# A change to a kernel

A Trainium2 kernel in Tile for eight cores. Each change is traced through the code before it is run; then its result is given, and at the end why.

## The inputs

From the reference program:

~~~python
kernel_name = 'mk_seq_postln_d1_jaxref_r4_c571bc'
~~~

The reference program's inputs, by name, type and shape, before any split over the cores:

~~~text
L0_attn_x: bfloat16 [2, 2048, 256]
L0_attn_w_qkv: bfloat16 [256, 16, 192]
L0_attn_b_qkv: bfloat16 [16, 192]
L0_attn_w_out: bfloat16 [16, 64, 256]
L0_attn_b_out: bfloat16 [256]
L0_ffn_w1_w: bfloat16 [1024, 256]
L0_ffn_w1_s: bfloat16 [1024]
L0_ffn_w2_w: bfloat16 [1024, 256]
L0_ffn_w2_s: bfloat16 [1024]
L0_ffn_h1_w: bfloat16 [1024, 1024]
L0_ffn_h1_s: bfloat16 [1024]
L0_ffn_h2_w: bfloat16 [1024, 1024]
L0_ffn_h2_s: bfloat16 [1024]
L0_ffn_w3_w: bfloat16 [256, 1024]
L0_ffn_w3_s: bfloat16 [256]
~~~

## The kernel

This version passes the check below.

~~~python
import collections
import contextlib
import math
import ml_dtypes
import numpy as np
import concourse.bass as bass
from concourse import mybir
from concourse.masks import make_identity
BF = mybir.dt.bfloat16
F32 = mybir.dt.float32
ACT = mybir.ActivationFunctionType
OP = mybir.AluOpType
PSUM = bass.MemoryType.PSUM
G8 = [list(range(8))]
S, DM, H, DH = 2048, 256, 16, 64
QT = 512
NC = S // QT
LIM = 30.0
QSCALE = 1.0 / math.sqrt(192.0)
EPS = 1e-5
def input_shard_spec():
    return {
        "L0_ffn_w1_w": (("core_a", "core_b", "hbm"), None),
        "L0_ffn_w2_w": (("core_a", "core_b", "hbm"), None),
        "L0_ffn_h1_w": (("core_a", "core_b", "hbm"), None),
        "L0_ffn_h2_w": (("core_a", "core_b", "hbm"), None),
        "L0_ffn_w3_w": (None, ("core_a", "core_b", "hbm")),
    }
GROUPS = ((0, 4), (4, 8), (12, 8), (20, 2))
def _bf(a):
    return np.asarray(a, dtype=np.float32).astype(ml_dtypes.bfloat16)
def _rope_tables():
    inv = 1.0 / 10000.0 ** (np.arange(0, DH, 2, dtype=np.float64) / DH)
    fr = np.outer(inv, np.arange(S, dtype=np.float64))
    cos = np.tile(np.cos(fr), (4, 1))
    sin = np.tile(np.sin(fr), (4, 1))
    t = np.stack([cos, sin], axis=1).reshape(128, 2, NC, QT).transpose(0, 2, 1, 3)
    return _bf(np.ascontiguousarray(t))
def _slopes():
    start = 2.0 ** (-(2.0 ** (-(math.log2(H) - 3))))
    return np.array([start * start**i for i in range(H)], dtype=np.float64) * 8.0
def _alibi_rows():
    slopes = _slopes()
    pos = np.arange(S)
    lo, hi = (pos % 128).astype(np.float64), (pos // 128 * 128).astype(np.float64)
    one = np.ones(S)
    t = np.zeros((8, 8, 4, 2, S), dtype=np.float64)
    for core in range(8):
        for h in range(4):
            sl = slopes[4 * h + core % 4]
            s1 = float(_bf([sl])[0])
            s2 = float(_bf([sl - s1])[0])
            for j, s in enumerate((s1, s2)):
                t[core, 4 * j + 0, h] = [s * one, hi]
                t[core, 4 * j + 1, h] = [s * one, lo]
                t[core, 4 * j + 2, h] = [-hi, s * one]
                t[core, 4 * j + 3, h] = [-lo, s * one]
    return _bf(t)
def _rotation():
    t = np.zeros((128, 128))
    for m in range(128):
        t[m ^ 32, m] = 1.0 if m & 32 else -1.0
    return _bf(t)
def _decay_tables():
    slopes = _slopes()
    p = np.arange(128)
    ev = np.ones((8, 128, 16, 2), dtype=np.float64)
    fq = np.zeros((8, 128, 4), dtype=np.float64)
    for core in range(8):
        s2, s3 = slopes[8 + core % 4], slopes[12 + core % 4]
        for kb in range(16):
            if kb < 12:
                ev[core, :, kb, 0] = np.exp(s2 * (128 * (kb - 12) + p))
            ev[core, :, kb, 1] = np.exp(s3 * (128 * (kb - 12) + p) - 10.0)
        for i in range(4):
            fq[core, :, i] = np.exp(-s2 * (128 * i + p))
    fq = np.where(fq < 1e-37, 0.0, fq)
    ev = np.where(ev < 1e-37, 0.0, ev)
    return _bf(ev.reshape(8, 128, 32)), fq.astype(np.float32)
REACH = (1, 2, 5, 16)
assert all(
    math.exp(2 * LIM - s * (128 * r + 1)) / (1 - math.exp(-s)) < 2.0**-24
    for r, s in zip(REACH[:3], _slopes()[3:12:4])
)
def kernel(tc, ins, outs):
    nc = tc.nc
    out = outs[0]
    x, wqkv, bqkv = ins["L0_attn_x"], ins["L0_attn_w_qkv"], ins["L0_attn_b_qkv"]
    rope_d = nc.inline_tensor(_rope_tables(), name="ropetab")
    alibi_d = nc.inline_tensor(_alibi_rows(), name="alibitab")
    rot_d = nc.inline_tensor(_rotation(), name="rottab")
    ev_t, fq_t = _decay_tables()
    ev_d = nc.inline_tensor(ev_t, name="evtab")
    fq_d = nc.inline_tensor(fq_t, name="fqtab")
    P = tc.tile_pool
    stack = contextlib.ExitStack()
    cst = stack.enter_context(P(name="const", bufs=1))
    wk = stack.enter_context(P(name="work", bufs=2))
    attstack = contextlib.ExitStack()
    att = attstack.enter_context(P(name="att", bufs=1))
    att2 = attstack.enter_context(P(name="att2", bufs=2))
    pp = attstack.enter_context(P(name="probs", bufs=4))
    vps = attstack.enter_context(P(name="vps", bufs=1))
    w = xb = rope = QK = V = wqk = None
    xsrc = x[:].rearrange("b (c t p) d -> b c p t d", c=NC, p=128)
    def load_w():
        nonlocal w
        w = att.tile([128, 2, 4, 192], BF, name="w")
        wsrc = wqkv[:].rearrange("(k p) (h g) f -> g k p h f", p=128, g=4)
        for k in range(2):
            nc.sync.dma_start(out=w[:, k], in_=wsrc[bass.ds(group, 1), k].squeeze(0))
    def load_x(chunks=range(NC)):
        nonlocal xb, rope, QK, V, wqk
        if 0 in chunks:
            xb = [att.tile([128, 4, DM], BF, name=f"xb{c}") for c in range(NC)]
            rope = att.tile([128, NC, 2, QT], BF, name="rope")
            QK = att.tile([128, 2, NC, 2, QT], BF, name="QK")
        for c in chunks:
            nc.sync.dma_start(out=xb[c][:], in_=xsrc[bass.ds(batch, 1), c].squeeze(0))
            (nc.scalar if c < 2 else nc.gpsimd).dma_start(out=rope[:, c], in_=rope_d[:, c])
        if NC - 1 not in chunks:
            return
        V = att.tile([128, 16, 4, 65], BF, name="V")
        nc.gpsimd.memset(V[:, :, :, 64:65], 1.0)
        wqk = att.tile([128, 2, 4, 4, 32], BF, name="wqk")
    def load_wqk():
        for k in range(2):
            nc.vector.tensor_copy(wqk[:, k], w[:, k, :, 0:128].rearrange("p h (s d) -> p s h d", d=32))
    pid = nc.partition_id()
    batch, group = pid // 4, pid % 4
    load_x(range(1))
    load_w()
    bsrc = bqkv[:].rearrange("(h g) f -> g h f", g=4)[bass.ds(group, 1)].squeeze(0)
    bqk = cst.tile([4, 4, 32], BF, name="bqk")
    nc.scalar.dma_start(out=bqk[:], in_=bsrc[:, 0:128].rearrange("h (s d) -> s h d", d=32))
    bqn = cst.tile([4, 2, 64], BF, name="bqn")
    for a in range(2):
        nc.scalar.dma_start(
            out=bqn[2 * a : 2 * a + 2],
            in_=bsrc[:, 64 * a : 64 * a + 64].rearrange("(p j) e -> p j e", j=2),
        )
    bvr = cst.tile([2, 2, 64], BF, name="bvr")
    nc.scalar.dma_start(out=bvr[:], in_=bsrc[:, 128:192].rearrange("(p j) d -> p j d", j=2))
    ident = cst.tile([128, 128], BF, name="ident")
    make_identity(nc, ident[:])
    nones = att.tile([128, 2, 128], BF, name="nones")
    nc.gpsimd.memset(nones[:], 0.0)
    for h in range(4):
        nc.gpsimd.memset(nones[32 * h : 32 * h + 32, 0, 32 * h : 32 * h + 32], 7.125)
        nc.gpsimd.memset(nones[32 * h : 32 * h + 32, 1, 32 * h : 32 * h + 32], 0.037109375)
    warm = att.tile([128, 256], BF, name="warm")
    nc.vector.memset(warm[:], 0.0)
    nones64 = att.tile([128, 2, 128], BF, name="nones64")
    nc.gpsimd.memset(nones64[:], 0.0)
    for j in range(2):
        nc.gpsimd.memset(nones64[64 * j : 64 * j + 64, 0, 64 * j : 64 * j + 64], 7.125)
        nc.gpsimd.memset(nones64[64 * j : 64 * j + 64, 1, 64 * j : 64 * j + 64], 0.037109375)
    mask = att.tile([128, 128], BF, name="mask")
    nc.gpsimd.memset(mask[:], 0.0)
    nc.gpsimd.affine_select(
        mask[:], mask[:], pattern=[[1, 128]], base=0, channel_multiplier=-1, compare_op=OP.is_ge, fill=-30000.0
    )
    ones = cst.tile([128, 1], BF, name="ones")
    nc.gpsimd.memset(ones[:], 1.0)
    nhalf = cst.tile([128, 1], F32, name="nhalf")
    nc.gpsimd.memset(nhalf[:], -0.5)
    load_x(range(1, NC))
    rotm = att.tile([128, 128], BF, name="rotm")
    nc.scalar.dma_start(out=rotm[:], in_=rot_d[:])
    wn = att.tile([128, 2, 2, 2, 128], BF, name="wn")
    for k in range(2):
        nc.vector.tensor_copy(
            wn[:, k].rearrange("p a r (j e) -> p a r j e", j=2),
            w[:, k, :, 0:128].rearrange("p (r j) (a e) -> p a r j e", j=2, a=2),
        )
    load_wqk()
    AUG = att.tile([128, 2, 2, QT], BF, name="AUG")
    asrc = alibi_d[bass.ds(pid, 1)].squeeze(0).rearrange("r (p j) s t -> j r p s t", j=2)
    for j in range(2):
        for p in range(2):
            nc.sync.dma_start(out=AUG[64 * j : 64 * j + 8, p], in_=asrc[j, :, p, :, 0:QT])
    ev = att.tile([128, 16, 2], BF, name="ev")
    nc.sync.dma_start(out=ev[:].rearrange("p a h -> p (a h)"), in_=ev_d[bass.ds(pid, 1)].squeeze(0))
    fq = att.tile([128, 4], F32, name="fq")
    nc.sync.dma_start(out=fq[:], in_=fq_d[bass.ds(pid, 1)].squeeze(0))
    wsh = att.tile([128, 2560], BF, name="wsh")
    nc.gpsimd.dma_start(out=wsh[:, 0:256], in_=ins["L0_ffn_w1_w"][:])
    nc.gpsimd.dma_start(out=wsh[:, 256:512], in_=ins["L0_ffn_w2_w"][:])
    nc.gpsimd.dma_start(out=wsh[:, 512:1536], in_=ins["L0_ffn_h1_w"][:])
    nc.gpsimd.dma_start(out=wsh[:, 1536:2560], in_=ins["L0_ffn_h2_w"][:])
    w3sh = att.tile([128, 2, 128], BF, name="w3sh")
    nc.gpsimd.dma_start(out=w3sh[:], in_=ins["L0_ffn_w3_w"][:].rearrange("(a p) i -> p a i", p=128))
    s3 = cst.tile([128, DM], BF, name="s3")
    nc.gpsimd.dma_start(out=s3[:], in_=ins["L0_ffn_w3_s"][:].partition_broadcast(128))
    srow = cst.tile([32, 128], BF, name="srow")
    for i, n in enumerate(("w1", "w2", "h1", "h2")):
        nc.gpsimd.dma_start(out=srow[8 * i : 8 * i + 8], in_=ins[f"L0_ffn_{n}_s"][:].rearrange("(j p) -> j p", p=128))
    wo = cst.tile([128, 4, 2, DM], BF, name="wo")
    wosrc = ins["L0_attn_w_out"][:].rearrange("(p j g) d m -> j p d g m", p=2, j=2)
    for j in range(2):
        for p in range(2):
            nc.gpsimd.dma_start(out=wo[64 * j : 64 * j + 64, :, p], in_=wosrc[j, p])
    bo = cst.tile([128, DM], BF, name="bo")
    nc.gpsimd.dma_start(out=bo[:], in_=ins["L0_attn_b_out"][:].partition_broadcast(128))
    xo = cst.tile([128, NC, DM], BF, name="xo")
    osrc = x[:].rearrange("b (c s t) d -> b s t c d", c=NC, s=8)
    for b in range(2):
        nc.sync.dma_start(out=xo[64 * b : 64 * b + 64], in_=osrc[b, bass.ds(pid, 1)].squeeze(0))
    bnd = cst.tile([128, NC + 1], F32, name="bnd")
    alpha = cst.tile([128, NC + 1], F32, name="alpha")
    recvb = [cst.tile([128, 8, 2, 66 if c == 3 else 64], BF, name=f"rb{c}") for c in range(NC)]
    wT = att.tile([128, 22, 128], BF, name="wT")
    wAll = [cst.tile([128, 8, n, 128], BF, name=f"wAll{i}") for i, (_, n) in enumerate(GROUPS)]
    x1 = cst.tile([128, NC, DM], BF, name="x1")
    x1T = cst.tile([128, 2, 512], BF, name="x1T")
    hA = cst.tile([128, 8, 512], BF, name="hA")
    z = cst.tile([128, 8, 256], BF, name="z")
    bq = cst.tile([128, 4], F32, name="bq")
    bvT = cst.tile([128, 2], F32, name="bvT")
    bqN = cst.tile([128, 4], F32, name="bqN")
    scl = cst.tile([128, 32], F32, name="scl")
    csl = cst.tile([128, 16], F32, name="csl")
    psum = contextlib.ExitStack()
    psm = psum.enter_context(P(name="psm", bufs=2, space=PSUM))
    pss = psum.enter_context(P(name="pss", bufs=2, space=PSUM))
    pso = psum.enter_context(P(name="pso", bufs=1, space=PSUM))
    def f_bq():
        pt = psm.tile([128, 4], BF, name="misc")
        nc.tensor.transpose(pt[:], bqk[:].rearrange("s h d -> s (h d)"), ident[0:4, 0:4])
        nc.vector.tensor_scalar(bq[:, 0:2], pt[:, 0:2], QSCALE, None, op0=OP.mult)
        nc.vector.tensor_copy(bq[:, 2:4], pt[:, 2:4])
        pn = psm.tile([128, 4], BF, name="misc")
        nc.tensor.transpose(pn[:], bqn[:].rearrange("s j e -> s (j e)"), ident[0:4, 0:4])
        nc.vector.tensor_scalar(bqN[:, 0:2], pn[:, 0:2], QSCALE, None, op0=OP.mult)
        nc.vector.tensor_copy(bqN[:, 2:4], pn[:, 2:4])
        pv = psm.tile([128, 2], BF, name="misc")
        nc.tensor.transpose(pv[:], bvr[:].rearrange("p j d -> p (j d)"), ident[0:2, 0:2])
        nc.vector.tensor_copy(bvT[:], pv[:])
    def f_scl():
        pt = psm.tile([128, 32], BF, name="misc")
        nc.tensor.transpose(pt[:], srow[:], ident[0:32, 0:32])
        nc.vector.tensor_copy(scl[:], pt[:])
        nc.vector.tensor_scalar(csl[:, 0:8], scl[:, 0:8], 0.5, None, op0=OP.mult)
        nc.vector.tensor_tensor(csl[:, 8:16], csl[:, 0:8], scl[:, 8:16], op=OP.mult)
        nc.gpsimd.tensor_tensor(xo[:], xo[:], bo[:].unsqueeze(1).to_broadcast([128, NC, DM]), op=OP.add)
    xT, E, SQ, R, VP = {}, {}, {}, {}, {}
    def f_xT(c, eng=None):
        xT[c] = att2.tile([128, 2, QT], BF, name="xT")
        pt = psm.tile([128, 2, QT], BF, name="misc")
        for t in range(4):
            for k in range(2):
                nc.tensor.transpose(pt[:, k, 128 * t : 128 * t + 128], xb[c][:, t, 128 * k : 128 * k + 128], ident[:])
        if eng is nc.scalar:
            nc.scalar.copy(xT[c][:], pt[:])
        else:
            nc.vector.tensor_copy(xT[c][:], pt[:])
    def qk_mm(c, s, pq):
        for k in range(2):
            nc.tensor.matmul(pq, wqk[:, k, s].rearrange("p h d -> p (h d)"), xT[c][:, k], start=k == 0, stop=k == 1)
    def qk_evac(c, s, pq):
        if c not in E:
            E[c] = att2.tile([128, 4, QT], BF, name="E")
        nc.scalar.activation(E[c][:, s], pq, ACT.Identity, bias=bq[:, s : s + 1], scale=QSCALE if s < 2 else 1.0)
    def f_qk(c, s):
        pq = psm.tile([128, QT], F32, name="misc")
        qk_mm(c, s, pq[:])
        qk_evac(c, s, pq[:])
    def f_qk2(c, a):
        pq = pss.tile([128, 2, 512], F32, name="Sp")
        for f in (qk_mm, qk_evac):
            for b in range(2):
                f(c, 2 * a + b, pq[:, b])
    def f_sq(c, a, eng):
        if c not in SQ:
            SQ[c] = att.tile([128, 4, QT], BF, name="sq")
        d, e = SQ[c][:, 2 * a : 2 * a + 2], E[c][:, 2 * a : 2 * a + 2]
        if eng is nc.scalar:
            nc.scalar.activation(d, e, ACT.Square)
        else:
            eng.tensor_tensor(d, e, e, op=OP.mult)
    def guard(i, pn):
        nc.vector.reduce_max(bnd[:, i : i + 1], pn, axis=mybir.AxisListType.X)
        m = wk.tile([128, 1], F32, name="lim")
        nc.vector.tensor_scalar(m[:], bnd[:, i : i + 1], LIM, 1.0 / LIM, op0=OP.max, op1=OP.mult)
        nc.vector.reciprocal(alpha[:, i : i + 1], m[:])
    def f_norm(c):
        pn = psm.tile([128, QT], F32, name="misc")
        for s_ in range(4):
            nc.tensor.matmul(pn[:], nones[:, s_ // 2], SQ[c][:, s_], start=s_ == 0, stop=s_ == 3)
        guard(c + 1, pn[:])
    first = {}
    def c0_proj(a):
        pq = pss.tile([128, 2, 512], F32, name="Sp")
        for p in range(2):
            for k in range(2):
                nc.tensor.matmul(pq[:, p], wn[:, k, a, p], xT[0][:, k], start=k == 0, stop=k == 1)
        e = first["E", a] = hA[:, 2 * a : 2 * a + 2]
        for p in range(2):
            nc.scalar.activation(
                e[:, p], pq[:, p], ACT.Identity, bias=bqN[:, 2 * a + p : 2 * a + p + 1], scale=QSCALE if a == 0 else 1.0
            )
    def c0_cos(a, eng):
        e = first["E", a]
        t = first["cos", a] = hA[:, 4 + 2 * a : 6 + 2 * a]
        nc.vector.tensor_tensor(t, e, rope[:, 0, 0:1].to_broadcast([128, 2, QT]), op=OP.mult)
        if 0 not in SQ:
            SQ[0] = att.tile([128, 4, QT], BF, name="sq")
        eng.tensor_tensor(SQ[0][:, 2 * a : 2 * a + 2], e, e, op=OP.mult)
    def c0_rot(a):
        pr = pss.tile([128, 2, 512], F32, name="Sp")
        for p in range(2):
            nc.tensor.matmul(pr[:, p], rotm[:], first["E", a][:, p], start=True, stop=True)
        r = first["rot", a] = z[:, 4 * a : 4 * a + 4].rearrange("p (r b) t -> p r (b t)", r=2)
        nc.scalar.copy(r, pr[:])
    def c0_sin(a):
        r, t = first["rot", a], first["cos", a]
        nc.vector.tensor_tensor(r, r, rope[:, 0, 1:2].to_broadcast([128, 2, QT]), op=OP.mult)
        nc.vector.tensor_tensor(r, r, t, op=OP.add)
    def c0_norm(p):
        pn = psm.tile([128, QT], F32, name="misc")
        for a in range(2):
            nc.tensor.matmul(pn[:], nones64[:, a], SQ[0][:, 2 * a + p], start=a == 0, stop=a == 1)
        guard(p, pn[:])
        for a in (1, 0):
            nc.vector.tensor_scalar(
                QK[:, p, 0, a], first["rot", a][:, p], alpha[:, p : p + 1], None, op0=OP.mult
            )
    def f_trig(c, a):
        if c not in R:
            R[c] = att2.tile([128, 2, 2, QT], BF, name="R")
        e = E[c][:, 2 * a : 2 * a + 2]
        tcos = att2.tile([128, 2, QT], BF, name="tcos")
        tsin = att2.tile([128, 2, QT], BF, name="tsin")
        nc.vector.tensor_tensor(tcos[:], e, rope[:, c, 0:1].to_broadcast([128, 2, QT]), op=OP.mult)
        nc.vector.tensor_tensor(tsin[:], e, rope[:, c, 1:2].to_broadcast([128, 2, QT]), op=OP.mult)
        nc.vector.tensor_tensor(R[c][:, 0, a], tcos[:, 0], tsin[:, 1], op=OP.subtract)
        nc.vector.tensor_tensor(R[c][:, 1, a], tcos[:, 1], tsin[:, 0], op=OP.add)
    def f_scale(c, a):
        nc.vector.tensor_scalar(R[c][:, :, a], R[c][:, :, a], alpha[:, c + 1 : c + 2], None, op0=OP.mult)
    def f_move(c, sl=slice(0, 2), other=None):
        for h in range(4):
            p, j = h // 2, h % 2
            for half in range(2):
                lo = 64 * j + 32 * half
                eng = other if other and half else nc.sync
                eng.dma_start(out=QK[lo : lo + 32, p, c, sl], in_=R[c][32 * h : 32 * h + 32, half, sl])
    def f_rope(c, guarded=True):
        f_trig(c, 1)
        f_trig(c, 0)
        if guarded:
            f_norm(c)
        for a in (1, 0):
            if guarded:
                f_scale(c, a)
            f_move(c, slice(a, a + 1))
    def f_v(c, t2, eng=None):
        pv = psm.tile([128, 2, 4, 64], F32, name="misc")
        for i in range(2):
            t = 2 * t2 + i
            for k in range(2):
                nc.tensor.matmul(
                    pv[:, i], xT[c][:, k, 128 * t : 128 * t + 128], w[:, k, :, 128:192], start=k == 0, stop=k == 1
                )
        dst = V[:, 4 * c + 2 * t2 : 4 * c + 2 * t2 + 2, :, 0:64]
        if eng is nc.scalar:
            nc.scalar.copy(dst, pv[:])
        else:
            nc.vector.tensor_copy(dst, pv[:])
    def f_decay(c, g):
        if c not in VP:
            VP[c] = vps.tile([128, 4 * c + 4, 2, 65], BF, name=f"VP{c}")
        lo = 12 - 4 * c + 4 * g
        hs = slice(0 if g < c and c - g < 3 else 1, 2)
        n = hs.stop - hs.start
        nc.gpsimd.tensor_tensor(
            VP[c][:, 4 * g : 4 * g + 4, hs], V[:, 4 * g : 4 * g + 4, 2 + hs.start : 4],
            ev[:, lo : lo + 4, hs].unsqueeze(3).to_broadcast([128, 4, n, 65]), op=OP.mult,
        )
    def f_wtrans(g):
        m = min(4, 22 - 4 * g)
        pt = psm.tile([128, 4, 128], BF, name="misc")
        for i in range(m):
            j = 4 * g + i
            src = wsh[:, 128 * j : 128 * j + 128] if j < 20 else w3sh[:, j - 20]
            nc.tensor.transpose(pt[:, i], src, ident[:])
        if g < 5:
            nc.vector.tensor_copy(wT[:, 4 * g : 4 * g + m], pt[:, 0:m])
        else:
            nc.vector.tensor_tensor(
                wT[:, 20:22], pt[:, 0:2], s3[:].rearrange("p (a f) -> p a f", a=2), op=OP.mult
            )
    On, SB = {}, {}
    def f_otrans(c, hp):
        pt = psm.tile([128, QT], BF, name="misc")
        for i in range(4):
            nc.tensor.transpose(
                pt[:, 128 * i : 128 * i + 128],
                On[c][:, i, 2 * hp : 2 * hp + 2, :].rearrange("p h d -> p (h d)"),
                ident[:],
            )
        if c not in SB:
            SB[c] = att2.tile([128, 8, 2, 66 if c == 3 else 64], BF, name="sendb3" if c == 3 else "sendb")
        if c == 3 and hp == 0:
            nc.gpsimd.memset(SB[c][:, :, 0, 64:66], 0.0)
        if c == 3 and hp == 1:
            top = wk.tile([128, 1], F32, name="top")
            nc.vector.reduce_max(top[:], bnd[:], axis=mybir.AxisListType.X)
            nc.vector.tensor_scalar(
                SB[c][:, :, 1, 64:66], top[:].unsqueeze(2).to_broadcast([128, 8, 2]), LIM, None, op0=OP.is_gt
            )
        nc.vector.tensor_scalar(
            SB[c][:, :, hp, 0:64], pt[:].rearrange("p (s t) -> p s t", s=8), bvT[:, hp : hp + 1], None, op0=OP.add
        )
    def finish_head(c, h, O):
        if c not in On:
            On[c] = att2.tile([128, 4, 4, DH], BF, name="On")
        Ov = O[:, 0:260].rearrange("p (q e) -> p q e", e=65)
        rec = wk.tile([128, 4], F32, name="rec")
        nc.vector.reciprocal(rec[:], Ov[:, :, 64])
        nc.vector.tensor_tensor(
            On[c][:, :, h, :], Ov[:, :, 0:64], rec[:].unsqueeze(2).to_broadcast([128, 4, 64]), op=OP.mult
        )
    def layernorm(dst, src):
        st = wk.tile([128, 6], F32, name="st")
        nc.vector.bn_stats(st[:], src)
        mv = wk.tile([128, 2], F32, name="mv")
        nc.vector.bn_aggr(mv[:], st[:])
        ve = wk.tile([128, 1], F32, name="ve")
        nc.vector.tensor_scalar(ve[:], mv[:, 1:2], EPS, None, op0=OP.add)
        rs = wk.tile([128, 1], F32, name="rs")
        nc.gpsimd.tensor_tensor(rs[:], ve[:], nhalf[:], op=OP.pow)
        nc.vector.tensor_scalar(dst, src, mv[:, 0:1], rs[:], op0=OP.subtract, op1=OP.mult)
    def f_post1(c, pool):
        pr = pool.tile([128, DM], F32, name="misc")
        for g in range(4):
            for j in range(2):
                for b in range(2):
                    nc.tensor.matmul(
                        pr[64 * b : 64 * b + 64], recvb[c][:, 4 * b + g, j, 0:64], wo[:, g, j],
                        start=(g, j) == (0, 0), stop=(g, j) == (3, 1),
                    )
        r = wk.tile([128, DM], F32, name="r")
        nc.vector.tensor_tensor(r[:], pr[:], xo[:, c], op=OP.add)
        layernorm(x1[:, c], r[:])
    def f_post2(c, pool):
        pt = pool.tile([128, 2, 128], BF, name="misc")
        for k in range(2):
            nc.tensor.transpose(pt[:, k], x1[:, c, 128 * k : 128 * k + 128], ident[:])
        nc.vector.tensor_copy(x1T[:, :, 128 * c : 128 * c + 128], pt[:])
    def f_w12(o, lo, n, pool):
        p2 = pool.tile([128, 2, 256], F32, name="misc")
        pu, pv = p2[:, 0], p2[:, 1]
        for i, pt in enumerate((pu, pv)):
            for k in range(2):
                nc.tensor.matmul(
                    pt[:, 0:n], wAll[0][:, o, 2 * i + k], x1T[:, k, lo : lo + n],
                    start=(i, k) == (0, 0), stop=k == 1, skip_group_check=True,
                )
        th = wk.tile([128, 256], BF, name="th")
        nc.scalar.activation(th[:, 0:n], pu[:, 0:n], ACT.Tanh, scale=csl[:, o : o + 1])
        nc.vector.scalar_tensor_tensor(th[:, 0:n], th[:, 0:n], 1.0, pv[:, 0:n], op0=OP.add, op1=OP.mult)
        nc.vector.scalar_tensor_tensor(
            hA[:, o, lo : lo + n], pu[:, 0:n], csl[:, 8 + o : 9 + o], th[:, 0:n], op0=OP.mult, op1=OP.mult
        )
    def a2a(c):
        n = cc.remote_dma_broadcast_einops(
            recvb[c][:], SB[c][:], remote_sem=cc.sems[c], rearrange="R p S j t -> S p R j t"
        )
        cc.wait_inc(cc.sems[c], n, acquire=[recvb[c][:]])
    def f_h1pre(o):
        pu = psm.tile([128, 256], F32, name="misc")
        for k in range(8):
            nc.tensor.matmul(pu[:], wAll[1][:, o, k], hA[:, k, 0:256], start=k == 0, stop=k == 7)
        nc.scalar.activation(z[:, o], pu[:], ACT.Copy, scale=scl[:, 16 + o : 17 + o])
    cc = None
    with tc.collective(replica_groups=G8, shared_outs=[t[:] for t in recvb + wAll], sems=8) as cc:
        def wgather(i):
            lo, n = GROUPS[i]
            k = cc.remote_dma_broadcast_einops(
                wAll[i][:], wT[:, lo : lo + n], remote_sem=cc.sems[4 + i], repeat="R p a f -> S p R a f"
            )
            cc.wait_inc(cc.sems[4 + i], k, acquire=[wAll[i][:]])
        def pieces(c, h, kbs):
            r = []
            for kb in kbs:
                i = max(0, kb - 4 * c)
                r.append((h, kb, i, min(4, kb + REACH[h] + 1 - 4 * c) - i))
            return r
        def bins(c):
            b = 4 * c
            if c == 0:
                half = (
                    [(2, [0]), (2, [1, 3]), (2, [2], 0, [0]), (0, [1, 2]), (0, [3])],
                    [(3, [0]), (3, [1, 3]), (3, [2], 1, [2]), (1, [0, 3]), (1, [1])],
                )
            else:
                far = [(3, [k]) for k in range(b)]
                off = [(2, [b - 5, b - 3])] if c > 1 else [(2, [b - 3])]
                half = (
                    off + [(2, [b - 2]), (2, [b - 1]), (2, [b - 4, b + 2]), (2, [b]), (2, [b + 1, b + 3])]
                    + [(0, [b - 1, b, b + 3]), (0, [b + 1, b + 2])],
                    far + [(3, [b]), (3, [b + 1, b + 3]), (3, [b + 2])]
                    + [(1, [b - 2, b]), (1, [b - 1, b + 2]), (1, [b + 1, b + 3])],
                )
            return [
                [sum((pieces(c, e[k], e[k + 1]) for k in range(0, len(e), 2)), []) for e in hf] for hf in half
            ]
        units, first_unit, left, ends = [], [], {}, {}
        for c in range(NC):
            first_unit.append(len(units))
            b0, b1 = bins(c)
            extra = max(0, len(b1) - len(b0))
            us = [(b1[k], b1[k + 1]) for k in range(0, extra - extra % 2, 2)]
            rest = b1[extra - extra % 2 :]
            us += [(b0[k] if k < len(b0) else [], rest[k]) for k in range(len(rest))]
            for u in us:
                for bank in u:
                    for h, kb, i, n in bank:
                        left[c, h] = left.get((c, h), 0) + 1
                        ends[c, h] = len(units)
                        if kb < 4 * c:
                            left[c, h, "off"] = left.get((c, h, "off"), 0) + 1
                units.append((c, u))
        first_unit.append(len(units))
        Ptile, Obank, late = {}, {}, []
        def scores(u):
            c, banks = units[u]
            Sp = pss.tile([128, 2, 512], F32, name="Sp")
            todo, width = [], []
            for b, bank in enumerate(banks):
                col = 0
                for k, (h, kb, i, n) in enumerate(bank):
                    todo.append((k, b, col, h, kb, i, n))
                    col += 128 * n
                width.append(col)
            todo.sort()
            for k, b, col, h, kb, i, n in todo:
                rows, p = slice(64 * (h % 2), 64 * (h % 2) + 64), h // 2
                aug = h < 2 or (h == 2 and kb >= 4 * c)
                diag = kb >= 4 * c
                nc.tensor.matmul(
                    Sp[:, b, col : col + 128 * n],
                    QK[rows, p, kb // 4, 1, 128 * (kb % 4) : 128 * (kb % 4) + 128],
                    QK[rows, p, c, 0, 128 * i : 128 * (i + n)],
                    start=col == 0, stop=not (aug or diag), skip_group_check=True,
                )
            for k, b, col, h, kb, i, n in todo:
                rows, p = slice(64 * (h % 2), 64 * (h % 2) + 8), h // 2
                if h < 2 or (h == 2 and kb >= 4 * c):
                    d = 128 * (4 * c + i - kb)
                    nc.tensor.matmul(
                        Sp[:, b, col : col + 128 * n], AUG[rows, p, 1, 0:128], AUG[rows, p, 0, d : d + 128 * n],
                        start=False, stop=kb < 4 * c, skip_group_check=True,
                    )
            for k, b, col, h, kb, i, n in todo:
                if kb >= 4 * c:
                    nc.tensor.matmul(
                        Sp[:, b, col : col + 128], ident[:], mask[:], start=False, stop=True, skip_group_check=True
                    )
            Ptile[u] = pp.tile([128, 2, 512], BF, name="Pt")
            for b in range(2):
                lo, hi = (0, 2) if width[0] == width[1] else (b, b + 1)
                if b < lo or hi == 2 and lo == 0 and b or not width[b]:
                    continue
                nc.scalar.activation(Ptile[u][:, lo:hi, 0 : width[b]], Sp[:, lo:hi, 0 : width[b]], ACT.Exp)
        def piece_values(c, u, b, col, h, kb, i, n):
            first = (c, h) not in Obank
            if first:
                Obank[c, h] = pso.tile([128, 512], F32, name=f"O{h % 2}")
            O = Obank[c, h]
            scaled = h == 3 or (h == 2 and kb < 4 * c)
            vv = VP[c][:, kb, h - 2] if scaled else V[:, kb, h]
            for t in range(n):
                nc.tensor.matmul(
                    O[:, 65 * (i + t) : 65 * (i + t) + 65], Ptile[u][:, b, col + 128 * t : col + 128 * t + 128], vv,
                    start=first and t == 0, stop=left[c, h] == 1, skip_group_check=True,
                )
            left[c, h] -= 1
            if kb < 4 * c:
                left[c, h, "off"] -= 1
                if h == 2 and not left[c, h, "off"]:
                    with tc.high_priority():
                        Ov = O[:, 0:260].rearrange("p (q e) -> p q e", e=65)
                        nc.vector.tensor_tensor(
                            Ov, Ov, fq[:].unsqueeze(2).to_broadcast([128, 4, 65]), op=OP.mult
                        )
            if not left[c, h]:
                with tc.high_priority():
                    finish_head(c, h, O)
        def values(u):
            c, banks = units[u]
            todo, after = [], []
            for b, bank in enumerate(banks):
                col = 0
                for h, kb, i, n in bank:
                    e = (c, u, b, col, h, kb, i, n)
                    mixed = h == 2 and kb >= 4 * c and left.get((c, h, "off"))
                    (after if mixed else todo).append(e)
                    col += 128 * n
            todo = late + todo
            late[:] = after
            todo.sort(key=lambda e: (ends[e[0], e[4]] > u, (e[0], e[4]) not in Obank))
            for e in todo:
                piece_values(*e)
        fill = collections.defaultdict(list)
        def at(u, f, *a):
            fill[u].append((f, a))
        for i, s_ in enumerate((2, 3, 0, 1)):
            at(i, f_qk, 2, s_)
            at(8 + i, f_qk, 3, s_)
        at(3, f_sq, 2, 1, nc.gpsimd), at(3, f_sq, 2, 0, nc.gpsimd)
        at(4, f_v, 2, 0), at(4, f_v, 2, 1), at(6, f_xT, 3), at(7, f_rope, 2)
        at(11, f_sq, 3, 1, nc.gpsimd), at(11, f_sq, 3, 0, nc.gpsimd)
        at(12, f_v, 3, 0), at(13, f_v, 3, 1), at(16, f_rope, 3)
        at(0, f_decay, 1, 0), at(1, f_decay, 1, 1)
        for g in range(3):
            at(7 + g, f_decay, 2, g)
        for g in range(4):
            at(14 + g, f_decay, 3, g)
        at(6, f_scl)
        for g in range(6):
            at(1 + g, f_wtrans, g)
        at(2, wgather, 0), at(4, wgather, 1), at(6, wgather, 2), at(7, wgather, 3)
        for c in range(NC):
            done = sorted((max(ends[c, 2 * hp], ends[c, 2 * hp + 1]) + 4, hp) for hp in range(2))
            for u, hp in done:
                at(u, f_otrans, c, hp)
            at(u, a2a, c)
            if c < 3:
                at(u + 6, f_post1, c, psm), at(u + 9, f_post2, c, psm)
        for o in range(8):
            at(27 + o, f_w12, o, 0, 256, psm)
            at(min(36 + o, 42), f_h1pre, o)
            at(39 + o // 2, f_w12, o, 256, 128, psm)
        with tc.manual_schedule(engines={mybir.EngineType.PE}):
            for i in range(18):
                pw = psm.tile([128, 256], F32, name="misc")
                nc.tensor.matmul(pw[:], warm[:, 0:128], warm[:], start=True, stop=True)
            f_bq()
            with tc.high_priority():
                f_xT(0)
                c0_proj(1)
                c0_cos(1, nc.vector)
                c0_proj(0)
                c0_cos(0, nc.vector)
                c0_rot(1)
                f_xT(1, nc.scalar)
                c0_rot(0)
                c0_sin(1)
                c0_sin(0)
                c0_norm(0)
                c0_norm(1)
            f_v(0, 0, nc.scalar)
            f_qk2(1, 1)
            f_qk2(1, 0)
            f_v(0, 1, nc.scalar)
            f_decay(0, 0)
            f_sq(1, 1, nc.scalar)
            f_sq(1, 0, nc.scalar)
            f_xT(2, nc.scalar)
            f_v(1, 0, nc.scalar)
            f_rope(1)
            f_v(1, 1, nc.scalar)
            n = len(units)
            for u in range(n + 5):
                if u < n:
                    scores(u)
                if 0 <= u - 2 < n:
                    values(u - 2)
                for f, a in fill.pop(u, ()):
                    f(*a)
            assert not fill, sorted(fill)
    attstack.close()
    psum.close()
    flag = []
    def f_flag(pool):
        bad = cst.tile([128, 1], BF, name="bad")
        nc.vector.tensor_reduce(bad[:], recvb[3][:, :, 1, 64], axis=mybir.AxisListType.X, op=OP.max)
        yield
        pf = pool.tile([1, 1], F32, name="misc")
        nc.tensor.matmul(pf[:], bad[:], ones[:], start=True, stop=True)
        fl = cst.tile([1, 1], mybir.dt.int32, name="flag")
        nc.vector.tensor_copy(fl[:], pf[:])
        yield
        flag.append(nc.values_load(fl[:], min_val=0, max_val=128))
        yield
    def f_h(li, o, lo, n):
        src, dst = ((hA, hB), (hB, hC))[li]
        pu = psf.tile([128, 512], F32, name="misc")
        for k in range(8):
            nc.tensor.matmul(pu[:, 0:n], wAll[1 + li][:, o, k], src[:, k, lo : lo + n], start=k == 0, stop=k == 7)
        sc = 16 + 8 * li + o
        nc.scalar.activation(dst[:, o, lo : lo + n], pu[:, 0:n], ACT.Gelu, scale=scl[:, sc : sc + 1])
    def f_w3(cs, pipelined=False):
        n = len(cs)
        mv = wk.tile([128, n, 2], F32, name=f"mv{n}")
        rr = []
        for i, c in enumerate(cs):
            py = psf.tile([128, DM], F32, name="misc")
            for k in range(8):
                nc.tensor.matmul(
                    py[:], hC[:, k, 128 * c : 128 * c + 128], wAll[3][:, k].rearrange("p a f -> p (a f)"),
                    start=k == 0, stop=k == 7,
                )
            r = ffn.tile([128, DM], F32, name=f"r{c}")
            nc.vector.tensor_tensor(r[:], py[:], x1[:, c], op=OP.add)
            st = wk.tile([128, 6], F32, name="st")
            nc.vector.bn_stats(st[:], r[:])
            nc.vector.bn_aggr(mv[:, i], st[:])
            rr.append(r)
        ve = wk.tile([128, n], F32, name=f"ve{n}")
        nc.vector.tensor_scalar(ve[:], mv[:, :, 1], EPS, None, op0=OP.add)
        rs = wk.tile([128, n], F32, name=f"rs{n}")
        nc.gpsimd.tensor_tensor(rs[:], ve[:], nhalf[:].to_broadcast([128, n]), op=OP.pow)
        for i, c in enumerate(cs):
            y = ffn.tile([128, DM], BF, name=f"y{c}")
            nc.vector.tensor_scalar(
                y[:], rr[i][:], mv[:, i, 0:1], rs[:, i : i + 1], op0=OP.subtract, op1=OP.mult
            )
            k = cc.remote_dma_broadcast_einops(yall[c][:], y[:], remote_sem=cc.sems[c], repeat="R p f -> S p R f")
            cc.wait_inc(cc.sems[c], k, acquire=[yall[c][:]])
            for b in range(2):
                nc.sync.dma_start(out=ov[b, c], in_=yall[c][64 * b : 64 * b + 64])
    ov = out[:].rearrange("b (c r t) d -> b c t r d", c=NC, r=8)
    @contextlib.contextmanager
    def ffn_stage():
        nonlocal psf, ffn, hB, hC, yall, cc
        with (
            P(name="psf", bufs=8, space=PSUM, reuse_waits="tile") as psf,
            P(name="ffn", bufs=1, reuse_waits="tile") as ffn,
        ):
            hB = ffn.tile([128, 8, 512], BF, name="hB")
            hC = ffn.tile([128, 8, 512], BF, name="hC")
            yall = [ffn.tile([128, 8, DM], BF, name=f"yall{c}") for c in range(NC)]
            with tc.collective(replica_groups=G8, shared_outs=[t[:] for t in yall], sems=4) as cc:
                yield
    psf = ffn = hB = hC = yall = None
    ET = mybir.EngineType
    with ffn_stage(), tc.manual_schedule(engines={ET.PE, ET.DVE, ET.Pool}):
        nc.scalar.activation(hB[:, :, 0:256], z[:], ACT.Gelu)
        for o in range(8):
            f_h(0, o, 256, 128)
            if o == 6:
                f_post1(3, psf)
        flagging = f_flag(psf)
        next(flagging)
        for o in range(8):
            f_h(1, o, 0, 256)
            if o == 1:
                f_post2(3, psf)
            if o > 2:
                f_w12(o - 3, 384, 128, psf)
        f_w12(5, 384, 128, psf)
        next(flagging)
        f_w12(6, 384, 128, psf)
        f_w12(7, 384, 128, psf)
        f_w3((0, 1))
        for o in range(8):
            f_h(1, o, 256, 128)
        for o in range(2):
            f_h(0, o, 384, 128)
        f_w3((2,))
        for o in range(2, 8):
            f_h(0, o, 384, 128)
        for o in range(8):
            f_h(1, o, 384, 128)
        f_w3((3,))
        next(flagging)
    def safe():
        nonlocal att, att2, psm, cc
        with contextlib.ExitStack() as st:
            att = st.enter_context(P(name="satt", bufs=1))
            att2 = st.enter_context(P(name="satt2", bufs=1))
            psm = st.enter_context(P(name="spsm", bufs=2, space=PSUM))
            pss1 = st.enter_context(P(name="spss", bufs=1, space=PSUM))
            pso1 = st.enter_context(P(name="spso", bufs=1, space=PSUM))
            load_w()
            load_x()
            load_wqk()
            for d in (E, SQ, R, SB):
                d.clear()
            AL = att.tile([8, 4, 2, S], BF, name="AL")
            nc.sync.dma_start(
                out=AL[:].rearrange("r h s t -> r (h s t)"),
                in_=alibi_d[bass.ds(pid, 1)].squeeze(0).rearrange("r h s t -> r (h s t)"),
            )
            maskT = att.tile([128, 128], BF, name="maskT")
            nc.gpsimd.memset(maskT[:], 0.0)
            nc.gpsimd.affine_select(
                maskT[:], maskT[:], pattern=[[-1, 128]], base=0, channel_multiplier=1, compare_op=OP.is_ge, fill=-1e30
            )
            with tc.collective(replica_groups=G8, shared_outs=[t[:] for t in recvb], sems=4) as cc:
                for c in range(NC):
                    f_xT(c)
                    for s_ in range(4):
                        f_qk(c, s_)
                    f_rope(c, False)
                    f_v(c, 0)
                    f_v(c, 1)
                    On[c] = att2.tile([128, 4, 4, DH], BF, name="On")
                    for h in range(4):
                        for i in range(4):
                            qb = 4 * c + i
                            Sp = pss1.tile([128, S], F32, name="S")
                            pr = slice(64 * (h % 2), 64 * (h % 2) + 64)
                            q0 = 128 * qb
                            for ck in range(c + 1):
                                n = QT if ck < c else 128 * (i + 1)
                                k0 = QT * ck
                                nc.tensor.matmul(
                                    Sp[:, k0 : k0 + n],
                                    QK[pr, h // 2, c, 0, 128 * i : 128 * i + 128],
                                    QK[pr, h // 2, ck, 1, 0:n],
                                    start=True, stop=False, skip_group_check=True,
                                )
                                nc.tensor.matmul(
                                    Sp[:, k0 : k0 + n], AL[0:8, h, 0, q0 : q0 + 128], AL[0:8, h, 1, k0 : k0 + n],
                                    start=False, stop=ck < c, skip_group_check=True,
                                )
                            nc.tensor.matmul(
                                Sp[:, 128 * qb : 128 * qb + 128], ident[:], maskT[:], start=False, stop=True,
                                skip_group_check=True,
                            )
                            L = 128 * (qb + 1)
                            nm = wk.tile([128, 1], F32, name="nm")
                            nc.vector.reduce_max(nm[:], Sp[:, 0:L], axis=mybir.AxisListType.X)
                            nc.vector.tensor_scalar(nm[:], nm[:], -1.0, None, op0=OP.mult)
                            Pq = att2.tile([128, S], BF, name="Pq")
                            nc.scalar.activation(Pq[:, 0:L], Sp[:, 0:L], ACT.Exp, bias=nm[:])
                            O = pso1.tile([128, 65], F32, name="O")
                            for k0 in range(0, qb + 1, 8):
                                m = min(8, qb + 1 - k0)
                                pt = pso1.tile([128, 8, 128], BF, name="PT")
                                for j in range(m):
                                    nc.tensor.transpose(pt[:, j], Pq[:, 128 * (k0 + j) : 128 * (k0 + j) + 128], ident[:])
                                PT = att2.tile([128, 8, 128], BF, name="PTs")
                                nc.vector.tensor_copy(PT[:, 0:m], pt[:, 0:m])
                                for j in range(m):
                                    kb = k0 + j
                                    nc.tensor.matmul(O[:], PT[:, j], V[:, kb, h, :], start=kb == 0, stop=kb == qb)
                            rec = wk.tile([128, 1], F32, name="rec1")
                            nc.vector.reciprocal(rec[:], O[:, 64:65])
                            nc.vector.tensor_scalar(On[c][:, i, h, :], O[:, 0:64], rec[:], None, op0=OP.mult)
                    for hp in range(2):
                        f_otrans(c, hp)
                    a2a(c)
                    f_post1(c, psm)
                    f_post2(c, psm)
                for o in range(8):
                    f_w12(o, 0, 256, psm)
                    f_w12(o, 256, 256, psm)
        with ffn_stage():
            for li in range(2):
                for o in range(8):
                    f_h(li, o, 0, 512)
            f_w3((0, 1, 2))
            f_w3((3,))
    with tc.If(flag[0] > 0):
        safe()
    stack.close()
~~~

## The check

Each version is built for the chip and then run in the instruction-level simulator with its race detector on. The run must end, and the outputs must be finite and agree with the reference within bounds. A version can fail by a data race, a semaphore race, a deadlock, NaN or inf, wrong values, a read of memory that it has not written, or a refusal by the build. The simulator fills memory that was never written with NaN and refuses most reads of bytes that still belong to an earlier tile. Tile gives a tile its slot at its first write; tiles of one tag take their slots in the order in which the code first writes them, while other ready work may be reordered; a deadlock over slots is found when the kernel is built. The race detector takes semaphore waits and drains, with what follows from them, as order. Queue order serves between TensorE's matmuls and transposes, except in the row-tile case below; on another engine it does not order a compute instruction's write after an earlier compute instruction's read, whatever the distance. It also counts as data races, when nothing orders them, two engines on one PSUM bank and 32-partition quadrant, reads included; two matmuls from different row tiles of one tiling mode into one bank and quadrant; and two Pool instructions in which different Q7 cores both read or both write the same 16 partitions, the cores being counted from each operand's start partition. A wait on an engine's compute instruction covers its earlier compute instructions. Most reads of SBUF or PSUM bytes last written under another tensor's name are refused, padding included.

## Change 1, to the kernel above

~~~diff
--- before.py
+++ after.py
@@ -349,10 +349,10 @@
         f_trig(c, 0)
         if guarded:
             f_norm(c)
-        for a in (1, 0):
-            if guarded:
-                f_scale(c, a)
-            f_move(c, slice(a, a + 1))
+        if guarded:
+            f_scale(c, 1)
+            f_scale(c, 0)
+        f_move(c)
     def f_v(c, t2, eng=None):
         pv = psm.tile([128, 2, 4, 64], F32, name="misc")
         for i in range(2):
@@ -448,7 +448,7 @@
             nc.tensor.transpose(pt[:, k], x1[:, c, 128 * k : 128 * k + 128], ident[:])
         nc.vector.tensor_copy(x1T[:, :, 128 * c : 128 * c + 128], pt[:])
     def f_w12(o, lo, n, pool):
-        p2 = pool.tile([128, 2, 256], F32, name="misc")
+        p2 = pool.tile([128, 2, 512], F32, name="Sp") if pool is pss else pool.tile([128, 2, 256], F32, name="misc")
         pu, pv = p2[:, 0], p2[:, 1]
         for i, pt in enumerate((pu, pv)):
             for k in range(2):
@@ -607,11 +607,11 @@
             fill[u].append((f, a))
         for i, s_ in enumerate((2, 3, 0, 1)):
             at(i, f_qk, 2, s_)
-            at(8 + i, f_qk, 3, s_)
+            at(7 + i, f_qk, 3, s_)
         at(3, f_sq, 2, 1, nc.gpsimd), at(3, f_sq, 2, 0, nc.gpsimd)
-        at(4, f_v, 2, 0), at(4, f_v, 2, 1), at(6, f_xT, 3), at(7, f_rope, 2)
-        at(11, f_sq, 3, 1, nc.gpsimd), at(11, f_sq, 3, 0, nc.gpsimd)
-        at(12, f_v, 3, 0), at(13, f_v, 3, 1), at(16, f_rope, 3)
+        at(4, f_rope, 2), at(5, f_v, 2, 0), at(5, f_v, 2, 1), at(5, f_xT, 3)
+        at(10, f_sq, 3, 1, nc.gpsimd), at(10, f_sq, 3, 0, nc.gpsimd)
+        at(12, f_v, 3, 0), at(13, f_v, 3, 1), at(14, f_rope, 3)
         at(0, f_decay, 1, 0), at(1, f_decay, 1, 1)
         for g in range(3):
             at(7 + g, f_decay, 2, g)
@@ -627,11 +627,11 @@
                 at(u, f_otrans, c, hp)
             at(u, a2a, c)
             if c < 3:
-                at(u + 6, f_post1, c, psm), at(u + 9, f_post2, c, psm)
+                at(u + 5, f_post1, c, psm), at(u + 8, f_post2, c, psm)
         for o in range(8):
             at(27 + o, f_w12, o, 0, 256, psm)
-            at(min(36 + o, 42), f_h1pre, o)
-            at(39 + o // 2, f_w12, o, 256, 128, psm)
+            at(38 + o // 2, f_w12, o, 256, 128, pss if o > 3 else psm)
+            at(min(38 + o, 42), f_h1pre, o)
         with tc.manual_schedule(engines={mybir.EngineType.PE}):
             for i in range(18):
                 pw = psm.tile([128, 256], F32, name="misc")
~~~

### Trace

1. The diff hunk by hunk.
   - `f_rope`: both `f_scale` calls now come first, then a single `f_move(c)` with `sl=slice(0, 2)`. It touches `R[c]`, `QK` and eight DMAs instead of sixteen.
   - `f_w12`: when `pool is pss`, `p2` is `[128, 2, 512]` F32 under tag `Sp`; otherwise it is the old `[128, 2, 256]` under `misc`.
   - Fill table: `f_qk(3, ·)` moves to 7..10, `f_rope(2)` to 4, `f_v(2, ·)` and `f_xT(3)` to 5, `f_sq(3)` to 10, `f_rope(3)` to 14. Tags: `E`, `sq`, `R`, `xT`.
   - `f_post1` moves from u+6 to u+5 and `f_post2` from u+9 to u+8.
   - `f_w12(o, 256, 128)` moves to 38+o//2, with `pss` for o = 4..7; `f_h1pre(o)` moves to min(38+o, 42).

2. The unit numbers come first.
   - `bins(0)` gives 5 and 5 bins, so units 0..4.
   - c=1: `b0` has 8 bins and `b1` 10, extra 2, so 1+8 = 9 units, 5..13.
   - c=2: 8 and 14, extra 6, 3+8 = 11 units, 14..24.
   - c=3: 8 and 18, extra 10, 5+8 = 13 units, 25..37.
   - Hence n = 38, and the loop runs u = 0..42. The largest new key is 42, so `assert not fill` holds.

3. `f_move(c)` with both halves: the destination `QK[lo:lo+32, p, c, 0:2]` is [32, 2, 512], and the source `R[c][32h:32h+32, half, 0:2]` is [32, 2, 512]. Both a-planes are scaled by `f_scale(c, 1)` and `f_scale(c, 0)` before the DMA is traced, so Tile records the dependency. The unguarded call moves the planes straight after `f_trig`. This hunk closes.

4. Does `f_rope(2)` at 4 come before its inputs? `f_qk(2, ·)` is at 0..3 and `f_sq(2, ·)` at 3, so `E[2]` and `SQ[2]` are written earlier in the code. The first reader of `QK` chunk 2 is unit 14.
   - For c=3: `f_xT(3)` at 5, `f_qk(3)` at 7..10, and `f_sq(3)` at 10. The `at(10, f_qk, 3, 1)` entry is appended before the squares, so `E[3][:, 0:2]` is complete. `f_rope(3)` is at 14, ahead of unit 25.
   - Slots: `sq` has one slot. `SQ[3]` at 10 needs `f_norm(2)` at 4, which is earlier. `xT[3]` takes `xT[1]`'s slot, whose last reader is `f_v(1, 1)`, before the loop. `E[3]` takes `E[1]`'s slot and `R[3]` takes `R[1]`'s, both last read by work traced before the loop.
   - `f_decay(2, 2)` at 9 reads V from `f_v(2)` at 5, and `f_decay(3, 3)` at 17 reads V from `f_v(3)` at 12 and 13. No wait cycle appears.

5. Times of `f_post1` and `f_post2`. For c=0, heads 0 and 1 end at unit 4, so `a2a` is at 8, post1 at 13 and post2 at 16. For c=1, the end is 13, `a2a` at 17, post1 at 22, post2 at 25. For c=2, the end is 24, `a2a` at 28, post1 at 33, post2 at 36.
   - `f_w12(o, 0, 256)` from 27 reads `x1T` columns 0:256, complete at 25. `f_w12(o, 256, 128)` from 38 reads columns 256:384, written at 36. `f_h1pre` from 38 reads `hA[:, k, 0:256]`, last written at 34.
   - Post1 still follows `cc.wait_inc`, and each core's send precedes its own wait in code, so the earlier place only costs PE time. The order closes.

6. `pool is pss`: the closure variable `pss` is set once by `psum.enter_context`; `safe()` rebinds `psm` but not `pss`, and `psf` is another object. Only the loop's o = 4..7 calls take the new branch. The tile is 2*512*4 = 4096 bytes, the same as the scores' `Sp`, so PSUM stays at 4 + 2 + 2 = 8 banks. Space closes.

7. Where do `pu` and `pv` now lie? In the old tile `p2[:, 0]` and `p2[:, 1]` are 1024 bytes each, both inside one 2 KiB bank. In the `Sp` tile each is 512 fp32, so `pu` is in the first bank and `pv` in the second.
   - The matmul has `start=(i, k) == (0, 0)`. For i=0, k=0 it starts on `pu`. For i=1, k=0 the flag is False, and for i=1, k=1 it is False. Does anything clear the bits of the second bank?
   - The Trainium skill's PSUM page states that a first-flagged matmul clears the bits of the whole 2 KiB bank holding its output, and only that bank. So the start on `pu` no longer reaches `pv`. `skip_group_check=True` silences the group check on these matmuls.

8. What state does the second bank hold? The slots of `Sp` alternate. At u = 40 (o = 4, 5) the previous users of the two slots are units 36 and 37, the last score tiles.
   - In `scores`, every unit has a nonempty second bank, since `b1[k + 1]` or `rest[k]` always exists; its first piece has `start=col == 0` and writes columns 0.. with bits set.
   - Unit 36's second bank is `(1, [b-1, b+2])`: kb=11, i=0, n=2, columns 0:256. Unit 37's is `(1, [b+1, b+3])`: kb=13, i=1, n=3, columns 0:384, with `mask` values of -30000 added in columns 0:128.
   - So columns 0:128 have the bits set in both slots, on all 128 partitions. ScalarE's Exp only reads and clears nothing.

9. Consequence for o=4: `pv[:, 0:128]` becomes old scores plus both k products. For o=5 it becomes masked scores, with entries near -30000, plus the products. At u = 41, o=6 adds onto o=4's sum and o=7 onto o=5's. `th = (tanh + 1) * pv` and then `hA[:, o, 256:384]` take these values.
   - They are finite: score sums and -30000 multiplied by moderate `pu`, within bf16 range.
   - `f_h(0, o, 256, 128)` contracts over all eight k, so every token of chunk 2 is wrong, and `f_w3((2,))` sends it out. The layer norm does not hide it.

10. Might the simulator refuse this first, as a read of an earlier tile's bytes? The matmul has no PSUM input operand; the add is the written-bit behaviour, and the simulator follows those bits. DVE and ScalarE read `pu` and `pv` only after this tile's matmuls have written them. A refusal of the accumulation itself stays possible but is not shown by the printed lines.

11. Race and bank checks on the new path: the `Sp` slot is taken after the Exp of units 36 and 37 by Tile's release; ScalarE Tanh on `pu` and DVE on both banks are ordered by Tile's dependencies. The two `misc` and two `O` banks are unaffected.

12. Weighing: the rescheduling hunks close, and no cycle or missing writer appears. The certain fault on every schedule is the missing start in `pv`'s bank, because moving `pv` to a second bank separated it from the one clearing matmul. The forecast is finite but wrong outputs for chunk 2, with a refused stale accumulation as the lesser alternative.

Verdict before the run: it gives wrong values (chance of passing: 3 in 100).

### Result

The version read memory that it had not written, or went out of bounds.

~~~text
concourse.bass_interp.WorkerFailure: Worker process crashed during simulation: 1 (exit code 1), 2 (exit code 1), 3 (exit code 1), 4 (exit code 1), 5 (exit code 1), 6 (exit code 1), 7 (exit code 1), 8 (exit code 1)
Worker 1 raised RuntimeError: Attempt to read data for psum tensor Sp_1660 (id: 142) accessed memory that's potentially conflicting with
- Sp_1502 (line 528, id: 129)
(The other workers' errors are in this exception's `raised`, and on stderr.)
~~~

## Trying a fix

Step 7 found it, with steps 8 and 10 bearing on the form: `Sp_1660` is likely an `f_w12` tile from `pss`, and `Sp_1502` (line 528, id 129) the earlier score tile whose bytes its `pv` bank still holds. The unstarted `pv` accumulation is the refused read. Each bank needs its own start.

~~~diff
--- before.py
+++ after.py
@@ -455,5 +455,5 @@
                 nc.tensor.matmul(
                     pt[:, 0:n], wAll[0][:, o, 2 * i + k], x1T[:, k, lo : lo + n],
-                    start=(i, k) == (0, 0), stop=k == 1, skip_group_check=True,
+                    start=k == 0 and (i == 0 or pool is pss), stop=k == 1, skip_group_check=True,
                 )
         th = wk.tile([128, 256], BF, name="th")
~~~

In an `Sp` tile both `pu` and `pv` now begin with a start in their own bank, so columns 0:128 of each are overwritten before accumulation and only those columns are read. In a `misc` tile the single start stays, since a second would clear the bits of the shared bank. The PSUM total stays at eight banks. The remaining risk is a fault in the moved fills that the refusal hid; steps 2 to 6 found none. Chance of passing: 90 in 100.

The patched version passed the check.

The pass confirms that the refused read came from the missing start in the second bank, and shows that the rescheduled fills and the single `f_move(c)` hold in the same run, though none was tested alone; the patched version was not run on a chip. The patch cures the fault, adds no order and gives up no part of the change. No other printed matmul needs the same mend. In the `misc` tile a second start would have been harmless too: the sum in `pu` is complete before `pv` begins, and a start clears bits, not data.

## Why change 1 failed

The Trainium skill's PSUM page gives the deciding rule: a first-flagged matmul clears written bits only in the 2 KiB bank it writes, and an unflagged matmul adds wherever a bit is set. Before the change both halves filled one bank, 2 x 256 x 4 = 2048 bytes, so one start served both.

By the same page a chip would be harmed (not run): old scores, -30000 mask entries among them, would be summed silently into `pv`, hence into `hA`.

The trace in hindsight. Steps 7 and 8 reached the cause; step 10 chose the wrong outcome, and step 12's forecast and the verdict of wrong values carried it on. It argued that "The matmul has no PSUM input operand; the add is the written-bit behaviour", assuming that only instruction operands count as reads.

The simulator follows the written bits, as step 10 says, and the stated check settles the rest otherwise: "Most reads of SBUF or PSUM bytes last written under another tensor's name are refused, padding included". Adding to a set bit needs the old value, so it reads bytes last written under the score tile's name. Step 10 also left the refusal as "not shown by the printed lines", although step 8 had already shown set bits and an earlier tile's bytes.

Step 9 then describes what a chip would compute. The simulator stops at the first such matmul, before o=6 or o=7 can add anything.

To carry over. When a PSUM tile's parts move from one bank to two, check that each bank gets its own start, or is zeroed first so that adding and overwriting give the same sum. In this simulator an unflagged matmul onto set bits of an earlier tile is a refused read, before any wrong value appears.
